# A change to a kernel

A Trainium2 kernel in raw Bass. Each change is traced through the code before it is run; then its result is given, and at the end why.

## The inputs

From the reference program:

~~~python
kernel_name = 'mk_conv_attn_hybrid_d2_conv_nchw512_r2_a7524b'
~~~

The reference program's inputs, by name, type and shape:

~~~text
x: float32 [2, 256, 32, 32]
L0_conv_norm_w: float32 [256]
L0_conv_norm_b: float32 [256]
L0_conv_wq: float32 [256, 256]
L0_conv_bq: float32 [256]
L0_conv_wk: float32 [256, 256]
L0_conv_bk: float32 [256]
L0_conv_wv: float32 [256, 256]
L0_conv_bv: float32 [256]
L0_conv_wp: float32 [256, 256]
L0_conv_bp: float32 [256]
L1_attn_Wq: float32 [256, 256]
L1_attn_bq: float32 [256]
L1_attn_Wk: float32 [256, 256]
L1_attn_bk: float32 [256]
L1_attn_Wv: float32 [256, 256]
L1_attn_bv: float32 [256]
L1_attn_Wo: float32 [256, 256]
L1_attn_bo: float32 [256]
L1_ffn_Wg: float32 [256, 8]
L1_ffn_bg: float32 [8]
L1_ffn_W1: float32 [8, 256, 384]
L1_ffn_b1: float32 [8, 384]
L1_ffn_W2: float32 [8, 384, 256]
L1_ffn_b2: float32 [8, 256]
~~~

## The kernel

This version passes the check below. Parts that the changes do not touch are left out, as marked.

~~~python
from contextlib import ExitStack
import numpy as np
import concourse.bass as bass
from concourse import mybir
ALU = mybir.AluOpType
ACT = mybir.ActivationFunctionType
AX_X = mybir.AxisListType.X
F32 = mybir.dt.float32
F16 = mybir.dt.float16
U32 = mybir.dt.uint32
U8 = mybir.dt.uint8
P = 128
B = 2
C = 256
CC = C // P
N = 1024
NT = N // P
HALF = N // 2
QUARTER = N // 4
HEADS = 8
# ... lines 21 to 24 left out
E = 8
H = 384
HC = H // P
T = B * N
TT = T // P
TILES = 2 * TT + E - 1
# ... lines 31 to 33 left out
SPEC_SCALE = 1.0 / 32
# ... lines 35 to 84 left out
def conv_attn_moe_kernel(nc, g, out):
    with ExitStack() as ctx:
        def sb(name, shape, dt=F32):
            return ctx.enter_context(nc.sbuf_tensor(name, shape, dt))
        def sem(name):
            return ctx.enter_context(nc.semaphore(name))
        def view(region, at_kb, dims, dt):
            size = int(np.prod(dims)) * (2 if dt == F32 else 1)
            flat = region[:, int(at_kb * 512):int(at_kb * 512) + size]
            if dt == F32:
                flat = flat.bitcast(F32)
            names = "abc"[:len(dims)]
            return flat.rearrange(f"p ({' '.join(names)}) -> p {' '.join(names)}", **dict(zip(names[1:], dims[1:]))) \
                if len(dims) > 1 else flat
# ... lines 99 to 110 left out
        ones = sb("ones", [1, P], F16)
# ... lines 112 to 118 left out
        late = sb("late", [P, 12 * 1024], F16)
        wraw = view(late, 0, [8, CC * C], F32)
        def raw(which, chunk):
            return wraw[:, which, chunk * C:(chunk + 1) * C]
        WQ, WK, WV, WP = range(4)
        prep = sb("prep", [P, 3 * 1024 + 256], F16)
        wpT = view(prep, 0, [CC, C], F32)
# ... lines 126 to 139 stand in the diff
        x_sb = [view(l0, 24 * b, [CC, N], F32) for b in range(B)]
        h = [[view(l0, 24 * b + 8 + 4 * i, [CC, N], F16) for i in range(2)] for b in range(B)]
        z = [[view(l0, 24 * b + 16 + 4 * i, [CC, N], F16) for i in range(2)] for b in range(B)]
        bn = sb("bn", [P, B * CC, 2, 6])
# ... lines 144 to 146 left out
        tiles = sb("tiles", [P, 8 * 1024], F16)
# ... lines 148 to 150 left out
        u = [sb(f"u_{i}", [P, 2, C], F16) for i in "hl"]
        sm = sb("sm", [P, 5, B * NT])
        part, top_of = sb("part", [P, 2, B * NT]), sb("top_of", [P, 2, B * NT])
        t1g = sb("t1", [P, B, NT, C + E])
        t1, t1_scores = t1g[:, :, :, 0:C], t1g[:, :, :, C:]
# ... lines 156 to 158 left out
        work = sb("work", [P, 8 * 1024], F16)
        h32 = view(work, 0, [2, N], F32)
        xn = view(work, 0, [NT, C], F32)
        xf32 = [view(work, 8, [NT, C], F32), view(tiles, 4, [NT, C], F32)]
        ub32 = view(work, 8, [C + 1], F32)[0:1, :]
        xf = [view(work, 4 * i, [NT, C], F16) for i in range(2)]
# ... lines 165 to 177 stand in the diff
        by_sum = sb("by_sum", [BH, BH])
        w32 = cs[:, :, :].rearrange("p a b -> p (a b)")
        wh = bp_all[:, :].rearrange("p (n x) -> p n x", n=4)
        wh_raw = sb("wh_raw", [P, NT * BH])
        Y32 = [view(late, 0, [NT, C], F32), view(late, 16, [NT, C], F32)]
        cx32 = [view(late, 8, [CC, N], F32), view(tiles, 0, [CC, N], F32)]
        yn = val
        ehalf = [view(tiles, 8, [CC, 3 * QUARTER], F32), view(work, 0, [CC, 3 * QUARTER], F32)]
        RING, FIRST = [], {}
# ... lines 187 to 190 left out
        def step_fills(n):
# ... lines 192 to 200 left out
            if n == 13:
                ring("woWg", 1, "V")
            if n in (14, 15):
                ring(f"D0_{n - 14}", 2, "V", 1)
        for args in [("gn0", 1, "V"), ("wpT", 1, "V"), ("gn0", 1, "V"), ("A", 1, "V", 1), ("small", 1, "V"),
                     ("UW", 1, "V", 1), ("G0_0", 2, "V", 1), ("G0_1", 2, "V", 1)]:
            ring(*args)
# ... lines 208 to 215 stand in the diff
            if f < len(PREP_BANKS):
                return PREP_BANKS[f]
            if f < PHASE2:
                return VALUE_BANK if RING[f][2][0] == "U" else EXTRA_BANK
# ... lines 220 to 222 left out
        def bank(f):
            return ps[:, bank_of(f), :]
# ... lines 225 to 228 left out
        filled, v_taken, a_taken, high_made = sem("filled"), sem("v_taken"), sem("a_taken"), sem("high_made")
        sums_full, sums_taken = sem("sums_full"), sem("sums_taken")
        def fills(name):
            return [f for f, (_, _, n) in enumerate(RING) if n == name]
        def wait_taken(eng, f):
            eng.wait_ge(v_taken if RING[f][0] == "V" else a_taken, taken_count(f))
        s_full, s_exp = sem("s_full"), sem("s_exp")
        x_in = [sem(f"x_in{q}") for q in range(B * CC)]
        w_in, aw_in, small_in, late_in, const_in, fwd_in = sem("w_in"), sem("aw_in"), sem("small_in"), sem("late_in"), sem("const_in"), sem("fwd_in")
        inv32_in = sem("inv32_in")
        rows_ready, mean_ready, spread_ready, affine_ready = sem("rows_ready"), sem("mean_ready"), sem("spread_ready"), sem("affine_ready")
        h32_ready, h0_high, h0_low, h1_high, h1_low = sem("h32_ready"), sem("h0_high"), sem("h0_low"), sem("h1_high"), sem("h1_low")
        bias_ready, p_high, p_low, u_ready = sem("bias_ready"), sem("p_high"), sem("p_low"), sem("u_ready")
        var_ready, rstd_ready, xf32_ready, xf_high, xf_ready = (sem(n) for n in ("var_ready", "rstd_ready", "xf32_ready", "xf_high", "xf_ready"))
# ... lines 243 to 249 stand in the diff
        out_sem = sem("out_sem")
        consts_made = sem("consts_made")
        ACTV = nc.scalar.activation
        V, PL, PE = nc.vector, nc.gpsimd, nc.tensor
        xrows = nc.dram_tensor("token_rows_dram", (T, C), F32).ap()
        yrows = nc.dram_tensor("expert_rows_dram", (2 * T + TILES * P, C), F32).ap()
# ... lines 256 to 262 stand in the diff
        numbers = inv32[:, :].bitcast(F16)[:, 0:P * TT + TILES * 2 * TT]
        row_number = numbers[:, 0:P * TT].rearrange("p (r q) -> p r q", q=TT)
        tile_number = numbers[:, P * TT:].rearrange("p (t q) -> p t q", q=2 * TT)
        iota_tile, spare_row = route_f32[:, 0:TILES], route_f32[:, TILES:2 * TILES]
        thresholds, scan_mask = route_f32[:, 2 * TILES:2 * TILES + TT], route_f32[:, 2 * TILES + TT:]
        wg_sb = sb("wg_sb", [P, CC, E])
# ... lines 269 to 271 left out
        experts = view(l0, 0, [E, 2 * CC * H], F32)
        first_16 = view(l0, 0, [E, 4 * CC * H], F16)
        stage = [view(prep, 0, [CC * H], F32), view(prep, 3, [CC * H], F32), view(late, 19, [CC * H], F32)]
# ... lines 275 to 281 stand in the diff
        cum = small_b[:, P + 4 * TT:P + 4 * TT + 4 * E].rearrange("p (k e) -> p k e", k=4)
        rt = view(work, 0, [5, TT * E], F32)
        oh = view(work, 3, [3, TT * E], F16)
        oh32 = view(work, 4, [2, TT * E], F32)
        slot = view(work, 5, [3, 2 * TT], F32)
        slot16 = view(work, 5.375, [2, 2 * TT], F16)
        slot_u = view(work, 5.5, [3, 2 * TT], F32).bitcast(U32)
# ... lines 289 to 304 left out
        wg_in, ffn_in, b1_in, b2_in = sem("wg_in"), sem("ffn_in"), sem("b1_in"), sem("b2_in")
        stage_in, we_high, we_low = [sem(f"stage_in{i}") for i in range(3)], sem("we_high"), sem("we_low")
        w2_in, row_out = sem("w2_in"), sem("row_out")
        gate_ready, gexp_ready, choice_ready, perm_part, idx_ready, where_ready = (
            sem(n) for n in ("gate_ready", "gexp_ready", "choice_ready", "perm_part", "idx_ready", "where_ready"))
        gates_ready = sem("gates_ready")
        OUT_PAIRS = ((0, 1), (2, 3), (4, 5), (6,), (7,))
        hot_weighed = sem("hot_weighed")
        gathered = [sem(f"gathered{k}") for k in range(6)]
        scattered = [sem(f"scattered{k}") for k in range(4)]
        x_turned, x_high_made, x_taken, hid_full, gelu_done, y_full, y_taken = (
            sem(n) for n in ("x_turned", "x_high_made", "x_taken", "hid_full", "gelu_done", "y_full", "y_taken"))
        y_in = [[sem(f"y{c + 1}_in{q}") for q in range(8)] for c in range(2)]
        combined, out_turned, out_taken, last_taken = sem("combined"), sem("out_turned"), sem("out_taken"), sem("last_taken")
# ... lines 319 to 324 left out
        def _(sp):
            for b in range(B):
                for k in range(CC):
                    sp.dma_start(x_sb[b][:, k, :], g["x"][b].rearrange("(k p) a b -> k p (a b)", p=P)[k]).then_inc(x_in[b * CC + k], 16)
                if b == 0:
                    sp.dma_start(const[:, :], g["const_f32"]).then_inc(const_in, 16)
                    for n, name in enumerate(["L0_conv_norm_w", "L0_conv_norm_b", "L0_conv_bq", "L0_conv_bk", "L0_conv_bv"]):
                        sp.dma_start(cols[:, n, :], g[name].rearrange("(k p) -> p k", p=P), allow_slow_non_contiguous=True).then_inc(small_in, 16)
# ... lines 333 to 339 stand in the diff
                sp.dma_start(b1_sb[:, E - 1 - e, :], g["L1_ffn_b1"][e].rearrange("(k p) -> p k", p=P), allow_slow_non_contiguous=True).then_inc(b1_in, 16)
            def first_load(e):
                if e >= 3:
                    sp.wait_ge(we_low, e - 2)
                sp.dma_start(stage[e % 3].rearrange("p (k h) -> p k h", k=CC),
# ... lines 345 to 352 left out
            sp.wait_ge(u_ready, B * NT)
            sp.dma_start(const16, g["const_f16"]).then_inc(ffn_in, 16)
            sp.dma_start(route_f32, g["route_f32"]).then_inc(ffn_in, 16)
# ... lines 356 to 359 left out
            sp.wait_ge(spec_ready, B)
            for e in range(E):
                sp.dma_start(b2_all[:, E - 1 - e, :], g["L1_ffn_b2"][e].partition_broadcast(P)).then_inc(b2_in, 16)
            wait_taken(sp, FIRST["I1"] + 3)
            sp.dma_start(numbers, g["numbers_f16"]).then_inc(ffn_in, 16)
            for b in range(B):
                sp.wait_ge(yn_ready, b + 1)
                sp.dma_start(xrows.rearrange("(p j) c -> p j c", p=P)[:, b * NT:(b + 1) * NT, :], yn[b][:, :, :]).then_inc(row_out, 16)
            for c in range(2):
                for k in range(4):
                    sp.wait_ge(scattered[k], 16 * len(range(k, TILES - 1 + c, 4)))
                for q in range(8):
                    sp.dma_start(ygot[c][:, 2 * q:2 * q + 2, :],
                                 yrows[c * T:(c + 1) * T, :].rearrange("(p j) c -> p j c", p=P)[:, 2 * q:2 * q + 2, :]).then_inc(y_in[c][q], 16)
            for pairs in OUT_PAIRS:
                b, of = pairs[0] // 4, slice(pairs[0] % 4 * 2 * P, (pairs[-1] % 4 + 1) * 2 * P)
                sp.wait_ge(out_taken, 1 + pairs[-1])
                if pairs[-1] == 7:
                    sp.wait_ge(last_taken, 1)
                sp.dma_start(out[b].rearrange("(k p) a b -> p k (a b)", p=P)[:, :, of], outT[:, b * CC:(b + 1) * CC, of]).then_inc(out_sem, 16)
            sp.wait_ge(out_sem, 16 * len(OUT_PAIRS))
        @block.gpsimd
        def _(pool):
# ... lines 383 to 389 stand in the diff
            pool.wait_ge(consts_made, 2)
            def group_root(b):
                wait_taken(pool, fills(f"gn{b}")[1])
# ... lines 393 to 395 left out
            PL.tensor_tensor(h[0][1][:, 0, :], h32[:, 0, :], h[0][0][:, 0, :], ALU.subtract).then_inc(h0_low, 1)
# ... lines 397 to 399 left out
            for n in range(B * NT):
                if n in (5, 6):
                    k = n - 5
                    pool.wait_ge(h1_high, k + 1)
                    PL.tensor_tensor(h[1][1][:, k, :], h32[:, k, :], h[1][0][:, k, :], ALU.subtract).then_inc(h1_low, 1)
                for half in range(2):
                    s = slice(half * HALF, (half + 1) * HALF)
                    pool.wait_ge(p_high, 2 * n + half + 1)
                    if n >= 2:
                        pool.wait_ge(sums_full, n - 1)
                    PL.tensor_tensor(Pt[1][:, n % 2, s], prob[:, n % 2, s], Pt[0][:, n % 2, s], ALU.subtract).then_inc(p_low, 1)
                if n == 1:
                    group_root(1)
# ... lines 413 to 421 stand in the diff
            cross_products(0)
            cross_products(1)
            rstd(2)
# ... lines 425 to 439 left out
        def _(act):
# ... lines 441 to 446 left out
            def make_high(f, dst, src, **kw):
                act.wait_ge(filled, f + 1)
                ACTV(dst, src, ACT.Identity, **kw).then_inc(high_made, 1)
            def take(f, dst, src, **kw):
                act.wait_ge(filled, f + 1)
                ACTV(dst, src, ACT.Identity, **kw).then_inc(a_taken, 1)
# ... lines 453 to 455 left out
            def normalise(b):
# ... lines 457 to 459 left out
                for k in range(CC):
                    q = b * CC + k
                    ACTV(h32[:, k, :], x_sb[b][:, k, :], ACT.Identity, bias=gn[:, 7, q:q + 1],
                         scale=gn[:, 6, q:q + 1]).then_inc(h32_ready, 1)
            def z_high(b, m, halves=range(2)):
                wait_taken(act, FIRST["small"])
# ... lines 466 to 472 left out
            def xf_hi(b):
                for i, part in enumerate((slice(0, 4), slice(4, 8))):
                    act.wait_ge(xf32_ready, 2 * b + i + 1)
                    ACTV(xf[0][:, part, :], xf32[b][:, part, :], ACT.Identity).then_inc(xf_high, 1)
# ... lines 477 to 483 left out
            def delays():
                act.wait_ge(peak_ready, 1)
                ACTV(dspace[2][0:BH, :], dspace[0][0:BH, :], ACT.Exp, bias=top[:, 16:17], scale=1.0 / (N * DK)).then_inc(exp_ready, 1)
            def first_high(e):
                act.wait_ge(stage_in[e % 3], 16 * (e // 3 + 1))
# ... lines 489 to 494 stand in the diff
                    last = ACTV(yn[b][:, j, :], t1[:, b, j, :], ACT.Identity, bias=trs[b][:, 2, j:j + 1], scale=trs[b][:, 1, j:j + 1])
                last.then_inc(yn_ready, 1)
            def turned_tokens(b, parts=range(4)):
                for k in parts:
                    f = fills(f"YT{b}")[k]
                    take(f, tT[b][:, :, k * 2 * P:(k + 1) * 2 * P], bank(f).rearrange("p (k t) -> p k t", k=CC))
# ... lines 501 to 507 left out
            for n in range(B * NT):
# ... lines 509 to 521 left out
                for half in range(2):
                    s = slice(half * HALF, (half + 1) * HALF)
                    ACTV(prob[:, n % 2, s], psS[:, s], ACT.Exp, bias=sm[:, 2, n:n + 1], accum_out=part[:, half, n:n + 1]).then_inc(s_exp, 1)
                if n >= 2:
                    act.wait_ge(sums_full, n - 1)
                for half in range(2):
                    s = slice(half * HALF, (half + 1) * HALF)
                    act.wait_ge(s_exp, 2 * n + half + 1)
                    ACTV(Pt[0][:, n % 2, s], prob[:, n % 2, s], ACT.Identity).then_inc(p_high, 1)
                if n == 3:
                    normalise(1)
                if n in (4, 5):
                    act.wait_ge(h32_ready, CC + n - 3)
                    ACTV(h[1][0][:, n - 4, :], h32[:, n - 4, :], ACT.Identity).then_inc(h1_high, 1)
                if n in (6, 7):
                    z_high(1, n - 6, range(1, 2))
                if n == 11:
# ... lines 539 to 555 stand in the diff
            first_high(3)
# ... lines 557 to 568 stand in the diff
            ACTV(gt[:, 1, :], gt[:, 0, :], ACT.Exp).then_inc(gexp_ready, 1)
            ACTV(part[:, 0, 0:1], half_neg[:, 0:1], ACT.Gelu)
            act.wait_ge(b1_in, 16 * E)
            act.wait_ge(where_ready, 1)
            for i in range(TILES + 1):
                if i < TILES:
# ... lines 575 to 577 left out
                    ACTV(xT[:, i % 2, 0, :], psx[i % 2], ACT.Identity).then_inc(x_high_made, 1)
# ... lines 579 to 589 left out
            for q in range(8):
                act.wait_ge(out_turned, q + 1)
                ks = slice(0, 1 if q == 7 else CC)
                ACTV(out_part(q)[:, ks, :], out_bank(q)[:, ks, :], ACT.Identity).then_inc(out_taken, 1)
        @block.vector
        def _(dve):
            steps = [0]
            def step(ins):
                steps[0] += 1
                ins.then_inc(v_step, 1)
                dve.wait_ge(v_step, steps[0])
            def full(f):
                dve.wait_ge(filled, f + 1)
            def low(f, dst, src, hi, scalar=1.0, op0=ALU.mult):
                full(f)
                dve.wait_ge(high_made, high_count(f))
                V.scalar_tensor_tensor(out=dst, in0=src, scalar=scalar, in1=hi, op0=op0, op1=ALU.subtract).then_inc(v_taken, 1)
            V.memset(ones[:, :], 1.0)
            step(V.memset(dc_row[:, :], 0.0))
            V.memset(dc_row[:, 0:1], float(N)).then_inc(rows_ready, 1)
# ... lines 610 to 617 left out
            def group_mean(b):
# ... lines 619 to 621 left out
                V.tensor_copy(gn[:, 1, q], bank(f)[:, 0:CC]).then_inc(v_taken, 1)
# ... lines 623 to 626 left out
            def group_affine(b):
# ... lines 628 to 630 left out
                V.tensor_scalar(gn[:, 5, q], bank(f)[:, 0:CC], EPS_CONV, None, ALU.add).then_inc(v_taken, 1)
# ... lines 632 to 663 left out
            def attn_weight_low(w):
                f = FIRST[f"attnW{w}"]
                if w == 3:
                    full(f)
                    V.tensor_copy(woW[:, :, 0:C], bank(f).rearrange("p (k c) -> p k c", k=CC)).then_inc(v_taken, 1)
# ... lines 669 to 676 left out
            def score_max(n):
                wait_taken(dve, FIRST[f"U{n}"])
                r = uT[:, n % 2, C:C + 1]
                for half in range(2):
                    dve.wait_ge(s_full, 2 * n + half + 1)
# ... lines 682 to 685 left out
                V.tensor_tensor(sm[:, 2, n:n + 1], r, sm[:, 1, n:n + 1], ALU.subtract).then_inc(bias_ready, 1)
            def weigh_values(n):
# ... lines 688 to 693 left out
                V.scalar_tensor_tensor(out=u[1][:, n % 2, :], in0=uT[:, n % 2, 0:C], scalar=sm[:, 4, n:n + 1],
                                       in1=u[0][:, n % 2, :], op0=ALU.mult, op1=ALU.subtract).then_inc(u_ready, 1)
            def take_tokens(b):
                dve.wait_ge(sums_full, NT * (b + 1))
                for j in range(0, NT, 2):
                    V.tensor_tensor(t1[:, b, j:j + 2, :], psV[:, j:j + 2, :],
                                    bp_all[:, :].unsqueeze(1).to_broadcast([P, 2, C]), ALU.add).then_inc(sums_taken, 1)
                dve.wait_ge(sums_taken, (NT // 2) * (b + 1))
# ... lines 702 to 726 left out
            def xf_low(b):
                for i, part in enumerate((slice(0, 4), slice(4, 8))):
                    dve.wait_ge(xf_high, 2 * b + i + 1)
                    V.tensor_tensor(xf[1][:, part, :], xf32[b][:, part, :], xf[0][:, part, :], ALU.subtract).then_inc(xf_ready, 1)
            def x_low(b, m, parts=range(2)):
                for k in parts:
# ... lines 733 to 750 stand in the diff
                both = spec[:, :, :].rearrange("p i (a x) -> p i a x", x=BH)[:, :, :, b * HEADS:(b + 1) * HEADS]
                m = pair_mask[:, :, 0:HEADS]
                step(V.tensor_tensor(masked, m, ii, ALU.mult))
                V.tensor_tensor(both[:, 0], rr, masked, ALU.add)
                V.tensor_tensor(rest, ii, masked, ALU.subtract)
                step(V.tensor_tensor(cross, ir, ri, ALU.subtract))
                step(V.tensor_tensor(crossed_m, m, cross, ALU.mult))
                V.tensor_tensor(both[:, 1], crossed_m, rest, ALU.add).then_inc(spec_ready, 1)
            def first_low(e):
                dve.wait_ge(we_high, e + 1)
                V.tensor_tensor(first_16[:, E - 1 - e, CC * H:2 * CC * H], stage[e % 3], first_16[:, E - 1 - e, 0:CC * H], ALU.subtract).then_inc(we_low, 1)
# ... lines 762 to 767 stand in the diff
                step(V.tensor_copy(ev[:, 0, :], bank(fe)[hs, QUARTER:512]))
                V.tensor_tensor(ep[:, 0, :], ev[:, 0, :], bank(fe)[hs, 0:QUARTER], ALU.add)
                V.tensor_tensor(ep[:, 1, :], ev[:, 0, :], bank(fe)[hs, 0:QUARTER], ALU.subtract).then_inc(v_taken, 1)
# ... lines 771 to 775 left out
                V.tensor_tensor(corr[:, HALF:N], ep.rearrange("p a b -> p (a b)"), bank(fo)[hs, :], ALU.subtract).then_inc(v_taken, 1)
                wait_taken(dve, fo)
                step(V.max(top[:, 0:8], corr))
                V.tensor_scalar(top[:, 16:17], top[:, 0:1], -1.0 / (N * DK), None, ALU.mult).then_inc(peak_ready, 1)
# ... lines 780 to 786 left out
            def w_fold():
# ... lines 788 to 798 left out
                V.tensor_tensor(wT[1][:, :], fd, wT[0][:, :], ALU.subtract).then_inc(v_taken, 1)
            def gate_weights():
                f = FIRST["wgm"]
                full(f)
                V.tensor_tensor(wg_sb[:, :, :], wg_sb[:, :, :], bank(f)[:, 0:E].unsqueeze(1).to_broadcast([P, CC, E]), ALU.subtract).then_inc(v_taken, 1)
# ... lines 804 to 816 stand in the diff
                V.tensor_scalar(wh_raw[:, :], bank(f)[:, 0:NT * BH], SPEC_SCALE, None, ALU.mult).then_inc(v_taken, 1)
                wait_taken(dve, f)
                pairs = wh_raw[:, :].rearrange("p (a i x) -> p a i x", i=2, x=BH)
# ... lines 820 to 824 left out
            def apply_delays(b, halves=(1, 0)):
# ... lines 826 to 832 left out
                for half in halves:
# ... lines 834 to 840 left out
                    V.tensor_tensor(yr, rr, ii, ALU.subtract)
                    step(V.tensor_tensor(ir, vi, wide(last_turn, a), ALU.mult))
                    V.tensor_tensor(yi, ri, ir, ALU.add).then_inc(y_ready[b], 1)
            def inverse_even(b):
# ... lines 845 to 851 stand in the diff
                wait_taken(dve, f)
            def inverse_odd(b):
                for m in range(CC):
                    f = fills(f"I{b}")[CC + m]
                    full(f)
                    ee = ehalf[b][:, m, QUARTER:HALF + QUARTER]
                    first = V.tensor_tensor(cx32[b][:, m, 0:HALF], ee, bank(f), ALU.add)
                    if m == 1:
                        first.then_inc(cx_half, 1)
                    V.tensor_tensor(cx32[b][:, m, HALF:N], ee, bank(f), ALU.subtract).then_inc(v_taken, 1)
            def add_attention(b):
                for j in range(NT):
                    f = fills(f"O{b}")[j]
                    full(f)
                    V.scalar_tensor_tensor(out=t1g[:, b, j, :], in0=bank(f)[:, 0:C + E], scalar=1.0 / (N * SPEC_SCALE),
                                           in1=t1g[:, b, j, :], op0=ALU.mult, op1=ALU.add).then_inc(v_taken, 1)
                    if j:
# ... lines 869 to 876 stand in the diff
                wait_taken(dve, f)
            def gate_order(b):
                js = slice(b * NT, (b + 1) * NT)
                step(V.tensor_tensor(sc[:, js, :], t1_scores[:, b], trs[b][:, 1, :].unsqueeze(2).to_broadcast([P, NT, E]), ALU.mult))
                step(V.tensor_tensor(sc[:, js, :], sc[:, js, :], bg_all[:, :].unsqueeze(1).to_broadcast([P, NT, E]), ALU.add))
# ... lines 882 to 891 left out
            def route():
                chosen, count, upto, off, prods = (rt[:, k, :] for k in range(5))
                step(V.tensor_copy(chosen, gidx[:, :, :].rearrange("p j e -> p (j e)")))
                V.tensor_tensor(gt[:, 0, :], mx[:, :, 1], mx[:, :, 0], ALU.subtract).then_inc(gate_ready, 1)
# ... lines 896 to 919 left out
                last.then_inc(v_taken, 1)
# ... lines 921 to 927 left out
                V.tensor_tensor(onehot_t, hot, token_from_1.unsqueeze(1).to_broadcast([P, TILES, 2 * TT]), ALU.mult).then_inc(hot_weighed, 1)
                for q in range(0, 2 * TT, 8):
                    V.tensor_tensor(onehot_p[:, :, q:q + 8], row_number[:, :, 0:8],
                                    slot16[:, 0, q:q + 8].unsqueeze(1).to_broadcast([P, P, 8]), ALU.is_equal).then_inc(perm_part, 1)
# ... lines 932 to 960 left out
            def take_gathered(s):
                dve.wait_ge(x_high_made, s + 1)
                V.tensor_tensor(xT[:, s % 2, 1, :], psx[s % 2], xT[:, s % 2, 0, :], ALU.subtract).then_inc(x_taken, 1)
# ... lines 964 to 986 left out
            for n in range(B * NT + 1):
# ... lines 988 to 1001 left out
                if n == NT:
                    dve.wait_ge(late_in, 16 * 6)
# ... lines 1004 to 1007 left out
                    token_norm(0)
                if n == 11:
                    fold_tokens(0)
# ... lines 1011 to 1016 stand in the diff
                    x_low(0, n - 14)
            take_tokens(1)
            token_stats(1)
            token_norm(1)
            fold_tokens(1)
            xf_low(1)
            cross_spectrum(0, (0,))
# ... lines 1024 to 1038 stand in the diff
            delay_weights()
            apply_delays(0)
            apply_delays(1, (1,))
            inverse_even(0)
# ... lines 1043 to 1063 left out
        def _(pe):
            at = [0]
            def fill(name):
                f = at[0]
                at[0] += 1
                assert RING[f][2] == name
                if PHASE2 + 2 <= f < PHASE2 + 4:
                    pe.wait_ge(s_exp, 2 * B * NT)
                elif PHASE2 + 4 <= f < PHASE2 + 8:
                    pe.wait_ge(sums_taken, (NT // 2) * B)
                elif before_in_bank(f) is not None:
                    wait_taken(pe, before_in_bank(f))
                return bank(f)
# ... lines 1077 to 1084 left out
            def keep_busy(dst, n):
                for _ in range(n):
                    PE.matmul(dst, qkvW[0][:, 0, 0:P], qkvW[0][:, 0, 0:512], start=True, stop=True)
            def hl(pair, *ix):
                return tuple(t[ix] for t in pair)
            S = slice(None)
            def group_means(b):
                pe.wait_ge(mean_ready, b + 1)
                PE.matmul(fill(f"gn{b}")[:, 0:CC], blockdiag, mv[:, b * CC:(b + 1) * CC, 0], start=True, stop=True).then_inc(filled, 1)
            def group_spreads(b):
                pe.wait_ge(spread_ready, b + 1)
                PE.matmul(fill(f"gn{b}")[:, 0:CC], blockdiag, gn[:, 4, b * CC:(b + 1) * CC], start=True, stop=True).then_inc(filled, 1)
            def attn_weight(w):
# ... lines 1098 to 1103 left out
                last.then_inc(filled, 1)
# ... lines 1105 to 1137 left out
            def project_values(n):
# ... lines 1139 to 1142 left out
                product(fill(f"U{n}")[:, 0:C + 1], [(hl(h[b], S, k, slice(i * P, (i + 1) * P)), hl(UW, S, k, S)) for k in range(CC)],
                        [(ones[:, :], t[:, 0:C + 1]) for t in ub]).then_inc(filled, 1)
            def scores(n):
                b, i = n // NT, n % NT
                if i == 0:
                    wait_taken(pe, FIRST[f"G{b}_1"] + 1)
                for half in range(2):
                    if n >= 1:
                        pe.wait_ge(s_exp, 2 * n - 1 + half)
                    product(psS[:, half * 512:(half + 1) * 512],
                            [(hl(z[b], S, k, slice(i * P, (i + 1) * P)), hl(h[b], S, k, slice(half * 512, (half + 1) * 512))) for k in range(CC)]).then_inc(s_full, 1)
            def residual(b):
                if b:
                    pe.wait_ge(sums_taken, (NT // 2) * b)
                else:
                    wait_taken(pe, FIRST["UW"])
# ... lines 1159 to 1175 left out
            def odd_spectrum(b, m):
# ... lines 1177 to 1179 left out
                product(fill(f"D{b}_{m}"), [(hl(xf, S, k, cs_), tuple(odd(t, k) for t in fwd)) for k in range(4)]).then_inc(filled, 1)
            def even_spectra(b, m):
# ... lines 1182 to 1187 left out
                last.then_inc(filled, 1)
            def project(b):
                pe.wait_ge(late_in, 16 * 6)
                wait_taken(pe, FIRST[f"D{b}_1"] + 1)
                for j in range(NT):
                    for lo, n in ((0, 512), (512, 256)):
                        more = [(dc_row[:, :], qkv_row[:, lo:lo + n])] if j == 6 else []
                        product(fill(f"Q{b}")[:, 0:n], [(hl(xhat, S, k, slice(j * P, (j + 1) * P)), hl(qkvW, S, k, slice(lo, lo + n))) for k in range(CC)],
                                more).then_inc(filled, 1)
            def correlate():
# ... lines 1198 to 1203 left out
                for which in range(2):
                    for k in range(2):
                        last = PE.matmul(dst[0:BH, which * QUARTER:(which + 1) * QUARTER], sp_(4 + 2 * which + k),
                                         even(inv32, which, k), start=(k == 0), stop=(k == 1))
                last.then_inc(filled, 1)
                dst = fill("C")
                for k in range(4):
# ... lines 1211 to 1218 stand in the diff
                dst = fill("W")
                keep_busy(dst, 8)
                wait_taken(pe, FIRST["T"])
                for j in range(NT):
# ... lines 1223 to 1229 left out
                last.then_inc(filled, 1)
            def inverse(b):
                for m in range(CC):
# ... lines 1233 to 1235 left out
                    pe.wait_ge(y_ready[b], 1)
# ... lines 1237 to 1240 left out
                    last.then_inc(filled, 1)
                for m in range(CC):
                    dst = fill(f"I{b}")
                    pe.wait_ge(y_ready[b], 2)
                    for k in range(4):
# ... lines 1246 to 1252 stand in the diff
                        pe.wait_ge(cx_half, b + 1)
                    if j == NT // 2:
# ... lines 1255 to 1267 stand in the diff
                last.then_inc(filled, 1)
            def gate(b, half):
                wait_taken(pe, FIRST["wgm"])
                wait_taken(pe, fills(f"YT{b}")[2 * half + 1])
                dst = fill(f"gate{b}")
                for j in range(NT // 2):
                    at_token = (half * NT // 2 + j) * P
                    for k in range(CC):
                        last = PE.matmul(dst[:, j * E:(j + 1) * E], tT[b][:, k, at_token:at_token + P], wg_sb[:, k, :],
                                         start=(k == 0), stop=(k == CC - 1))
# ... lines 1278 to 1284 stand in the diff
                last.then_inc(filled, 1)
            def gate_columns():
                wait_taken(pe, FIRST["wgm"])
# ... lines 1288 to 1296 stand in the diff
                if s >= 2:
                    pe.wait_ge(x_taken, s - 1)
                for k in range(CC):
                    last = PE.transpose(psx[s % 2][:, k * P:(k + 1) * P], gx[:, s % 6, k * P:(k + 1) * P], ident)
# ... lines 1301 to 1345 left out
            last.then_inc(filled, 1)
# ... lines 1347 to 1373 left out
                if n in (14, 15):
                    even_spectra(0, n - 14)
            sum_values(B * NT - 1)
# ... lines 1377 to 1390 stand in the diff
            out_project(0)
            out_project(1)
            pe.wait_ge(ffn_in, 48)
            dst = fill("rank")
            keep_busy(dst, 14)
            pe.wait_ge(choice_ready, 1)
            PE.matmul(dst[:, 0:TT * E], before, oh[:, 2, :], start=True, stop=True)
            PE.matmul(dst[:, TT * E:2 * TT * E], all_ones, oh[:, 2, :], start=True, stop=True).then_inc(filled, 1)
# ... lines 1399 to 1407 left out
            last.then_inc(filled, 1)
# ... lines 1409 to 1416 left out
            for i in range(TILES + RESULT_LAG):
                if i < TILES:
                    turn_gathered(i)
                first = hidden(i - 1) if 0 <= i - 1 < TILES else iter(())
# ... lines 1421 to 1466 left out
~~~

## The check

Each version is built for the chip and then run in the instruction-level simulator with its race detector on. The run must end, and the outputs must be finite and agree with the reference within bounds. A version can fail by a data race, a semaphore race, a deadlock, NaN or inf, wrong values, a read of memory that it has not written, or a refusal by the build. The simulator fills memory that was never written with NaN and refuses most reads of bytes that still belong to an earlier tile.

## Change 1, to the kernel above

~~~diff
--- before.py
+++ after.py
@@ -126,14 +126,13 @@
         A = [view(prep, 2 + i, [CC, C], F16) for i in range(2)]
         UW = [view(prep, 4 + 1.25 * i, [CC, C + 1], F16) for i in range(2)]
         gq = sb("gq", [P, CC])
-        ub = [sb(f"ub_{i}", [1, C + E], F16) for i in "hl"]
+        ub = [sb(f"ub_{i}", [1, C + 1], F16) for i in "hl"]
         qkvW = [sb(f"qkvW_{i}", [P, CC, 3 * C], F16) for i in "hl"]
         woW = sb("woW", [P, CC, C + E])
         cols = sb("cols", [P, 5, CC])
         NW, NB, BQ, BK, BV = range(5)
         bp_all = sb("bp_all", [P, C])
-        bo_row = sb("bo_row", [1, C + E])
-        bo_col = sb("bo_col", [P, CC])
+        bo_all = sb("bo_all", [P, C])
         qkv_row = view(late, 16, [3 * C], F32)[0:1, :]
         bg_all = sb("bg_all", [P, E])
         l0 = sb("l0", [P, 24 * 1024], F16)
@@ -165,13 +164,14 @@
         xhat = [view(work, 8 + 4 * i, [CC, N], F16) for i in range(2)]
         fold = [view(l0, 16, [4, C], F32), view(tiles, 0, [4, C], F32)]
         prod = [[view(r, 4 * i, [4, C], F32) for i in range(2)] for r in (late, work)]
+        CROSS_PARTS = (((0, 2), (2, 4)), ((0, 2), (2, 3), (3, 4)))
         cross_pool = [[view(late, 8 + 4 * i, [4, C], F32) for i in range(2)], [view(tiles, 4 * i, [4, C], F32) for i in range(2)]]
         delayed = [view(work, 4 * i, [4, C], F32) for i in range(4)]
         qk = sb("qk", [P, NT, 2 * C])
         val = [sb(f"val{b}", [P, NT, C]) for b in range(B)]
         cs = sb("cs", [P, 10, 4 * HEADS])
         spec = sb("spec", [P, 2, 4 * BH])
-        dspace = [view(tiles, 4 * i, [N], F32) for i in range(4)]
+        dspace = [view(tiles, 0, [N], F32), view(tiles, 4, [N], F32), view(work, 8, [N], F32)]
         even32 = view(work, 0, [4, QUARTER], F32)
         top = sb("top", [BH, 24])
         wT = [sb(f"wT_{i}", [P, NT * BH], F16) for i in "hl"]
@@ -208,8 +208,8 @@
         for n in range(B * NT):
             step_fills(n)
         PHASE2 = len(RING)
-        for args in [("Q0", 2 * NT, "A"), ("D1_0", 2, "V", 1), ("D1_1", 2, "V", 1), ("Q1", 2 * NT, "A"), ("YT0", 4, "A"), ("YT1", 4, "A"),
-                     ("C", 2, "V"), ("gate0", 2, "V"), ("gate1", 2, "V"), ("T", 1, "V"), ("W", 1, "V"), ("I0", 4, "V"), ("I1", 4, "V"),
+        for args in [("Q0", 2 * NT, "A"), ("D1_0", 2, "V", 1), ("D1_1", 2, "V", 1), ("YT0", 4, "A"), ("Q1", 2 * NT, "A"), ("YT1", 4, "A"),
+                     ("gate0", 1, "V"), ("C", 2, "V"), ("gate0", 1, "V"), ("gate1", 2, "V"), ("T", 1, "V"), ("W", 1, "V"), ("I0", 4, "V"), ("I1", 4, "V"),
                      ("O0", 8, "V"), ("O1", 8, "V"), ("rank", 1, "V"), ("perm", 1, "V")]:
             ring(*args)
         def bank_of(f):
@@ -243,7 +243,8 @@
         spec_ready, peak_ready, exp_ready, weight_ready = (sem(n) for n in ("spec_ready", "peak_ready", "exp_ready", "weight_ready"))
         y_ready, cx_half = [sem(f"y_ready{b}") for b in range(B)], sem("cx_half")
         shift_ready = sem("shift_ready")
-        yn_ready, bo_high, bo_ready = sem("yn_ready"), sem("bo_high"), sem("bo_ready")
+        yn_ready, biased = sem("yn_ready"), sem("biased")
+        even_ready = sem("even_ready")
         crossed = sem("crossed")
         v_step = sem("v_step")
         root_ready = sem("root_ready")
@@ -256,7 +257,6 @@
         late_consts = uT[:, :, :].rearrange("p a c -> p (a c)")
         small_a, small_b = (u[i][:, :, :].rearrange("p a c -> p (a c)").bitcast(F32) for i in range(2))
         const16 = late_consts[:, 0:P + TT].bitcast(F16)
-        bo16 = [t[:, 0:C + E] for t in ub]
         before, all_ones = (const16[:, k * P:(k + 1) * P] for k in range(2))
         token_from_1 = const16[:, 2 * P:]
         route_f32 = late_consts[:, P + TT:P + TT + 2 * TILES + TT + E * TT]
@@ -275,7 +275,7 @@
         expert_bytes = l0[:, :].bitcast(U8)
         EXPERT_BYTES = 4 * 2 * CC * H
         RESULT_LAG = 3
-        tT = [view(late, 8 * b, [CC, N], F32) for b in range(B)]
+        tT = [view(tiles, 8, [CC, N], F32), view(late, 8, [CC, N], F32)]
         sc, mx = (small_a[:, k * P:(k + 1) * P].rearrange("p (j e) -> p j e", e=E) for k in range(2))
         gidx = small_b[:, 0:P].bitcast(U32).rearrange("p (j e) -> p j e", e=E)
         gt = small_b[:, P:P + 4 * TT].rearrange("p (k j) -> p k j", k=4)
@@ -333,7 +333,6 @@
             for i, name in enumerate(["fwd_hi", "fwd_lo"]):
                 sp.dma_start(fwd[i][:, :], g[name]).then_inc(fwd_in, 16)
             sp.dma_start(wg_sb[:, :, :], g["L1_ffn_Wg"].rearrange("(k p) e -> p k e", p=P)).then_inc(wg_in, 16)
-            sp.dma_start(bo_col[:, :], g["L1_attn_bo"].rearrange("(k p) -> p k", p=P), allow_slow_non_contiguous=True).then_inc(wg_in, 16)
             sp.dma_start(inv32[:, :], g["inv_f32"]).then_inc(inv32_in, 16)
             sp.wait_ge(sums_full, B * NT)
             for e in range(E):
@@ -383,7 +382,7 @@
             PL.memset(half_neg[:, :], -0.5).then_inc(consts_made, 1)
             PL.memset(mean_of_all[:, :], 1.0 / C).then_inc(consts_made, 1)
             pool.dma_start(bp_all[:, :], g["L0_conv_bp"].partition_broadcast(P)).then_inc(late_in, 16)
-            pool.dma_start(bo_row[:, 0:C], g["L1_attn_bo"].rearrange("(a n) -> a n", a=1)).then_inc(late_in, 16)
+            pool.dma_start(bo_all[:, :], g["L1_attn_bo"].partition_broadcast(P)).then_inc(late_in, 16)
             pool.dma_start(bg_all[:, :], g["L1_ffn_bg"].partition_broadcast(P)).then_inc(late_in, 16)
             for n, name in enumerate(["bq", "bk", "bv"]):
                 pool.dma_start(qkv_row[:, n * C:(n + 1) * C], g[f"L1_attn_{name}"].rearrange("(a n) -> a n", a=1)).then_inc(late_in, 16)
@@ -413,9 +412,9 @@
                 if n == 9:
                     rstd(0)
             def cross_products(b):
-                for half in range(2):
-                    wait_taken(pool, fills(f"Q{b}")[NT * (half + 1) - 1])
-                    a = slice(2 * half, 2 * half + 2)
+                for first, last in CROSS_PARTS[b]:
+                    wait_taken(pool, fills(f"Q{b}")[4 * last - 2])
+                    a = slice(first, last)
                     for n, (qi, ki) in enumerate([(1, 0), (0, 1)]):
                         PL.tensor_tensor(cross_pool[b][n][:, a, :], qk[:, qi::2, 0:C][:, a, :], qk[:, ki::2, C:2 * C][:, a, :], ALU.mult).then_inc(crossed, 1)
             rstd(1)
@@ -489,6 +488,11 @@
                 if e == 0:
                     act.wait_ge(sums_full, B * NT)
                 ACTV(first_16[:, E - 1 - e, 0:CC * H], stage[e % 3], ACT.Identity).then_inc(we_high, 1)
+            def even_copies(b):
+                for m in range(CC):
+                    f = fills(f"I{b}")[m]
+                    act.wait_ge(filled, f + 1)
+                    ACTV(ehalf[b][:, m, 0:QUARTER], bank(f)[:, QUARTER:512], ACT.Identity).then_inc(even_ready, 1)
             def normal_rows(b):
                 act.wait_ge(shift_ready, b + 1)
                 for j in range(NT):
@@ -539,17 +543,12 @@
                     xf_hi(0)
                 if n in (14, 15):
                     x_high(0, n - 14, range(1, 2))
-            def out_bias_high():
-                act.wait_ge(late_in, 16 * 6)
-                act.wait_ge(filled, FIRST[f"U{B * NT - 1}"] + 1)
-                wait_taken(act, FIRST["woWg"])
-                ACTV(bo16[0], bo_row[:, :], ACT.Identity, scale=N * SPEC_SCALE).then_inc(bo_high, 1)
             take_qkv(0, range(6))
             xf_hi(1)
             take_qkv(0, range(6, NT))
-            out_bias_high()
             x_high(1, 0)
             x_high(1, 1)
+            turned_tokens(0)
             for e in range(3):
                 first_high(e)
             take_qkv(1, range(5))
@@ -557,12 +556,12 @@
             take_qkv(1, range(5, 7))
             first_high(4)
             take_qkv(1, range(7, NT))
-            turned_tokens(0)
-            first_high(5)
             turned_tokens(1)
-            for e in range(6, E):
+            for e in range(5, E):
                 first_high(e)
             delays()
+            even_copies(0)
+            even_copies(1)
             normal_rows(0)
             normal_rows(1)
             act.wait_ge(gate_ready, 1)
@@ -733,18 +732,20 @@
                     f = FIRST[f"D{b}_{m}"] + k
                     s = slice(k * 512, (k + 1) * 512)
                     low(f, xhat[1][:, m, s], bank(f), xhat[0][:, m, s])
-            def cross_spectrum(b, halves=range(2)):
-                for half in halves:
-                    wait_taken(dve, fills(f"Q{b}")[NT * (half + 1) - 1])
-                    a, ah = slice(2 * half, 2 * half + 2), slice(2 * half * HEADS, (2 * half + 2) * HEADS)
+            def cross_spectrum(b, parts):
+                for part in parts:
+                    first, last = CROSS_PARTS[b][part]
+                    made = 2 * (len(CROSS_PARTS[0]) * b + part)
+                    wait_taken(dve, fills(f"Q{b}")[4 * last - 2])
+                    a, ah = slice(first, last), slice(first * HEADS, last * HEADS)
                     for n, (qi, ki) in enumerate([(0, 0), (1, 1)]):
                         pr = prod[b][n][:, a, :]
                         step(V.tensor_tensor(pr, qk[:, qi::2, 0:C][:, a, :], qk[:, ki::2, C:2 * C][:, a, :], ALU.mult))
                         V.tensor_reduce(cs[:, n, ah], pr.rearrange("p a (h d) -> p (a h) d", d=DK), AX_X, ALU.add)
                     for n in range(2):
-                        dve.wait_ge(crossed, 4 * b + 2 * half + n + 1)
+                        dve.wait_ge(crossed, made + n + 1)
                         last = V.tensor_reduce(cs[:, 2 + n, ah], cross_pool[b][n][:, a, :].rearrange("p a (h d) -> p (a h) d", d=DK), AX_X, ALU.add)
-                if 1 not in halves:
+                if parts[-1] != len(CROSS_PARTS[b]) - 1:
                     return
                 step(last)
                 rr, ii, ir, ri, masked, rest, cross, crossed_m = (cs[:, n, :].rearrange("p (a h) -> p a h", h=HEADS) for n in range(8))
@@ -762,6 +763,7 @@
             def delays():
                 hs = slice(0, BH)
                 corr, left, weight = (t[hs, :] for t in dspace[0:3])
+                gate_take(0, (0,))
                 fe, fo = FIRST["C"], FIRST["C"] + 1
                 ev, ep = even32[hs, 0:2, :], even32[hs, 2:4, :]
                 full(fe)
@@ -804,13 +806,10 @@
             def gate_columns():
                 f = FIRST["woWg"]
                 full(f)
-                V.tensor_copy(woW[:, :, C:], bank(f)[:, 0:CC * E].rearrange("p (k e) -> p k e", e=E))
-                dve.wait_ge(late_in, 16 * 6)
-                V.tensor_copy(bo_row[:, C:], bank(f)[0:1, CC * E:(CC + 1) * E]).then_inc(v_taken, 1)
-            def out_bias_low():
-                dve.wait_ge(bo_high, 1)
-                V.scalar_tensor_tensor(out=bo16[1], in0=bo_row[:, :], scalar=N * SPEC_SCALE, in1=bo16[0],
-                                       op0=ALU.mult, op1=ALU.subtract).then_inc(bo_ready, 1)
+                V.tensor_copy(woW[:, :, C:], bank(f)[:, 0:CC * E].rearrange("p (k e) -> p k e", e=E)).then_inc(v_taken, 1)
+            def add_out_bias(b):
+                for part in (slice(0, 4), slice(4, 8)):
+                    V.tensor_tensor(t1[:, b, part, :], t1[:, b, part, :], bo_all[:, :].unsqueeze(1).to_broadcast([P, 4, C]), ALU.add).then_inc(biased, 1)
             def delay_weights():
                 f = FIRST["W"]
                 full(f)
@@ -845,7 +844,7 @@
                 for m in range(CC):
                     f = fills(f"I{b}")[m]
                     full(f)
-                    step(V.tensor_copy(ehalf[b][:, m, 0:QUARTER], bank(f)[:, QUARTER:512]))
+                    dve.wait_ge(even_ready, CC * b + m + 1)
                     e0 = ehalf[b][:, m, 0:QUARTER]
                     V.tensor_tensor(ehalf[b][:, m, QUARTER:HALF], e0, bank(f)[:, 0:QUARTER], ALU.add)
                     V.tensor_tensor(ehalf[b][:, m, HALF:HALF + QUARTER], e0, bank(f)[:, 0:QUARTER], ALU.subtract).then_inc(v_taken, 1)
@@ -869,8 +868,9 @@
                         wait_taken(dve, fills(f"O{b}")[j - 1])
                         V.bn_stats(tst[b][:, j - 1, :], t1[:, b, j - 1, :])
                 wait_taken(dve, f)
-            def gate_take(b):
-                for half, f in enumerate(fills(f"gate{b}")):
+            def gate_take(b, halves=range(2)):
+                for half in halves:
+                    f = fills(f"gate{b}")[half]
                     full(f)
                     V.tensor_copy(t1_scores[:, b, half * NT // 2:(half + 1) * NT // 2, :],
                                   bank(f)[:, 0:NT // 2 * E].rearrange("p (j e) -> p j e", e=E)).then_inc(v_taken, 1)
@@ -1011,6 +1011,7 @@
                     gate_weights()
                 if n == 13:
                     gate_columns()
+                    add_out_bias(0)
                 if n == 12:
                     xf_low(0)
                 if n in (14, 15):
@@ -1024,15 +1025,15 @@
             x_low(1, 0)
             x_low(1, 1)
             cross_spectrum(0, (1,))
-            out_bias_low()
             for e in range(2):
                 first_low(e)
+            add_out_bias(1)
             cross_spectrum(1, (0,))
             for e in range(2, 5):
                 first_low(e)
-            cross_spectrum(1, (1,))
+            cross_spectrum(1, (1, 2))
             delays()
-            gate_take(0)
+            gate_take(0, (1,))
             gate_take(1)
             w_fold()
             first_low(7)
@@ -1211,8 +1212,9 @@
                     last = PE.matmul(dst[0:BH, :], sp_(k), odd(inv32, k), start=(k == 0), stop=(k == 3))
                 last.then_inc(filled, 1)
             def weight_spectrum():
+                dst = fill("T")
+                keep_busy(dst, 6)
                 pe.wait_ge(weight_ready, 1)
-                dst = fill("T")
                 for j in range(NT):
                     last = PE.matmul(dst[:, j * BH:(j + 1) * BH], dspace[1][0:BH, j * P:(j + 1) * P], by_sum[:, :], start=True, stop=True)
                 last.then_inc(filled, 1)
@@ -1246,7 +1248,6 @@
                         last = PE.matmul(dst, Y32[b][:, k, m * P:(m + 1) * P], odd(inv32, k), start=(k == 0), stop=(k == 3))
                     last.then_inc(filled, 1)
             def out_project(b):
-                pe.wait_ge(bo_ready, 1)
                 for j in range(NT):
                     if j == 0:
                         wait_taken(pe, FIRST[f"I{b}"] + 2)
@@ -1255,13 +1256,11 @@
                         wait_taken(pe, FIRST[f"I{b}"] + 3)
                     dst = fill(f"O{b}")[:, 0:C + E]
                     for k in range(CC):
-                        PE.matmul(dst, cx32[b][:, k, j * P:(j + 1) * P], woW[:, k, :], start=(k == 0), stop=False)
-                    for i, row in enumerate(bo16):
-                        last = PE.matmul(dst, ones[:, :], row, start=False, stop=(i == 1))
+                        last = PE.matmul(dst, cx32[b][:, k, j * P:(j + 1) * P], woW[:, k, :], start=(k == 0), stop=(k == CC - 1))
                     last.then_inc(filled, 1)
             def turn_tokens(b, k):
                 dst = fill(f"YT{b}")
-                pe.wait_ge(sums_taken, (NT // 2) * b + k + 1)
+                pe.wait_ge(biased, 2 * b + k // 2 + 1)
                 for m in range(CC):
                     for a in range(2):
                         last = PE.transpose(dst[:, m * 2 * P + a * P:m * 2 * P + (a + 1) * P], t1[:, b, 2 * k + a, m * P:(m + 1) * P], ident)
@@ -1278,7 +1277,7 @@
                 last.then_inc(filled, 1)
             def gate_means():
                 pe.wait_ge(consts_made, 2)
-                pe.wait_ge(wg_in, 32)
+                pe.wait_ge(wg_in, 16)
                 dst = fill("wgm")
                 for k in range(CC):
                     last = PE.matmul(dst[:, 0:E], mean_of_all[:, :], wg_sb[:, k, :], start=(k == 0), stop=(k == CC - 1))
@@ -1288,9 +1287,7 @@
                 dst = fill("woWg")
                 for m in range(CC):
                     for o in range(CC):
-                        PE.matmul(dst[:, m * E:(m + 1) * E], raw(7, o)[:, m * P:(m + 1) * P], wg_sb[:, o, :], start=(o == 0), stop=(o == CC - 1))
-                for o in range(CC):
-                    last = PE.matmul(dst[0:1, CC * E:(CC + 1) * E], bo_col[:, o:o + 1], wg_sb[:, o, :], start=(o == 0), stop=(o == CC - 1))
+                        last = PE.matmul(dst[:, m * E:(m + 1) * E], raw(7, o)[:, m * P:(m + 1) * P], wg_sb[:, o, :], start=(o == 0), stop=(o == CC - 1))
                 last.then_inc(filled, 1)
             def turn_gathered(s):
                 pe.wait_ge(gathered[s % 6], 16 * (s // 6 + 1))
@@ -1377,14 +1374,16 @@
             project(0)
             spectra(1, 0)
             spectra(1, 1)
+            for k in range(4):
+                turn_tokens(0, k)
             project(1)
-            for b in range(B):
-                for k in range(4):
-                    turn_tokens(b, k)
+            for k in range(4):
+                turn_tokens(1, k)
+            gate(0, 0)
             correlate()
-            for b in range(B):
-                for half in range(2):
-                    gate(b, half)
+            gate(0, 1)
+            gate(1, 0)
+            gate(1, 1)
             weight_spectrum()
             inverse(0)
             inverse(1)
~~~

### Trace

1. Hunks in order.
   - `ub` shrinks to `C + 1`. `bo_row` and `bo_col` go, and `bo_all` [P, C] arrives.
   - `CROSS_PARTS` is added. `dspace` keeps three views: tiles 0-4, tiles 4-8 and work 8-12 KB.
   - The ring moves YT0 before Q1 and splits gate0 around C.
   - Semaphores `biased` and `even_ready` are added; `bo_high` and `bo_ready` go. `bo16` goes.
   - `tT` becomes tiles 8-16 and late 8-16 KB.
   - The `bo_col` DMA goes; the `bo_all` DMA replaces the `bo_row` one.
   - Pool `cross_products` and DVE `cross_spectrum` work by parts.
   - ACT gains `even_copies`, loses `out_bias_high` and reorders `turned_tokens` and `first_high`.
   - DVE gains `add_out_bias`, splits `gate_take`, and `inverse_even` waits on `even_ready`.
   - PE drops the bias rows, waits on `biased`, lowers `wg_in` to 16, adds `keep_busy` in T and reorders its calls.

2. Bias data. `late_in` still receives six DMAs: `bp_all`, `bo_all`, `bg_all` and three `qkv_row`. `dve.wait_ge(late_in, 16 * 6)` at n == NT precedes `add_out_bias(0)` at n == 13, so `bo_all` is loaded. `wg_in` has one remaining increment of 16, and `gate_means` waits for 16. The printed `ub` reader uses `t[:, 0:C + 1]`, which fits the smaller tile.

3. Bias values. Formerly the row was scaled by `N * SPEC_SCALE` and `add_attention` multiplied it by the inverse. Now it is added unscaled to t1. The scores formerly took bo·Wg through `bo_row[:, C:]`; now `turn_tokens` transposes the biased t1, so `gate` includes that term. `token_norm` for each batch is issued earlier on DVE, so attention still sees the unbiased token. `turn_tokens` waits `2 * b + k // 2 + 1`: k=0 gives 1, k=3 gives 2, and b=1, k=3 gives 4. `add_out_bias` makes two increments per batch, in that order. The counts agree.

4. Ring order. PE calls Q0 ×16, D1_0 ×2, D1_1 ×2, YT0 ×4, Q1 ×16, YT1 ×4, gate0, C ×2, gate0, gate1 ×2, T, W. This equals the new list. ACT takes Q0, YT0, Q1, YT1 in that order. DVE takes gate0[0] inside `delays`, then the two C fills, gate0[1] and gate1, then T in `w_fold`. The taken counts keep their meaning.

5. Cross parts. Two Q fills exist per `j`, a chunk of the spectrum, the first holding columns 0:512 (Q and K). For `last`=2 the awaited fill is 6, the Q/K fill of j=3; for 3 it is 10 (j=5); for 4 it is 14 (j=7). Fill 7 or 15 holds only values, which this product does not read. `crossed` for b=0 reaches 4. For b=1, `made` is 4, 6, 8, and Pool increments 5..10. Each wait meets its own product. `cross_spectrum(1, (1, 2))` ends with part 2, so the tail runs once.

6. Does tT[0] in tiles 8-16 meet xf32[1] in tiles 4-12? ACT takes YT0 after `x_high(1, *)`, hence after the D1 spectra, which consume `xf` made by `xf_low(1)`. The wait inside the spectra is left out, but PE needs both `xf` parts there. Its later neighbour ehalf[0], tiles 8-14, is written only after an I0 fill, which PE issues after both gate0 halves. tT[1] in late 8-16 follows `first_high(3)`, whose load needs `we_low` 1, after DVE has read cross_pool[0]. dspace[2] in work 8-12 replaces xhat[0] after the C fills, hence after `project(1)`. No collision shows there.

7. Cycles. `add_out_bias(1)` follows `first_low(0)` and `first_low(1)`, which need `first_high(0)` and `(1)`; those need only YT0, released by the early `add_out_bias(0)`. `first_high(3)` needs `we_low` 1, and `first_high(7)` needs 5, provided by `first_low(4)` before `delays`. Since DVE must take I1 before O0 in ring order, ACT waiting for I1 before `normal_rows(0)` closes no cycle.

8. `even_copies`. The old `step(V.tensor_copy(ehalf[b][:, m, 0:QUARTER], ...))` ran on DVE, in program order with every other DVE use of that memory. Now ACT writes as soon as `act.wait_ge(filled, f + 1)` passes. For b=0 the target is tiles 8-14, closed in step 6. For b=1 the target is `view(work, 0, [CC, 3 * QUARTER], F32)`: m=0 writes bytes 0-1 KB of work, and m=1 writes 3-4 KB.

9. Who else uses work 0-4 KB then? `delayed = [view(work, 4 * i, [4, C], F32) ...]`: delayed[0] is work 0-4 KB, four rows of 1 KB. `apply_delays` forms rr, ii, ir and ri on DVE for each half; the lines binding them are left out, but the four views named `delayed` match these four products. The main program prints `apply_delays(0)`, `apply_delays(1, (1,))`, `inverse_even(0)`. Half 0 of batch 1 must therefore be issued after `inverse_even(0)`, in left-out lines, because odd `inverse(1)` waits `y_ready[b]` 2.

10. Does anything hold ACT until that half 0 is finished? The I1 even fill waits `pe.wait_ge(y_ready[b], 1)`, met by half 1 alone. Its bank, with eight banks in rotation (the special cases cover PHASE2+2 to +7, and bank use before that is by wait), was last held by the fill eight earlier: I1[0] minus 8 is gate1[0] and I1[1] minus 8 is gate1[1], both taken before `w_fold`. PE program order only adds the odd I0 fills, which need `y_ready[0]` 2, from `apply_delays(0)`. ACT program order adds `even_copies(0)`. None of these waits on batch 1, half 0.

11. Does the half avoid the written bytes? If half 0 uses rows 0-1 of delayed[0], m=0 at 0-1 KB overlaps. If it uses rows 2-3, m=1 at 3-4 KB overlaps. So ACT's write to ehalf[1] and DVE's products for batch 1, half 0 touch the same bytes without an edge. The Trainium skill describes engines as independent processors, with unsynchronised access to one memory a hazard, so queue order on DVE does not hold ACT. The later `dve.wait_ge(even_ready, ...)` orders DVE reads after ACT, but not ACT after the earlier DVE use of `delayed`.

12. Remaining places. T's `keep_busy(dst, 6)` precedes transforms into the same bank on PE, and `start=True` overwrites it. `out_project` ends at `stop=(k == CC - 1)`. `even_ready` thresholds `CC * b + m + 1` run 1 to 4 and match ACT order. These close.

13. The fault found is the ACT write into ehalf[1] against DVE's `delayed` work area for batch 1, half 0. It rests partly on left-out lines for the exact views, but the printed waits provide no order. No earlier failure shows. The forecast is a data race in SBUF.

Verdict before the run: it fails with a data race (chance of passing: 21 in 100).

### Result

The version failed with a data race.

~~~text
RaceCondition: Single-core race (core 0)
WRITE(work) without proper synchronization with prior op READ(work) which is DVE instruction #373, but this WRITE is only synchronized with DVE instructions through #365.
Prior Instruction I-3076 : DVE TensorTensor wait:S[v_step]>=139 out=[dt.float32@late_set+4096:[[6144, 128], [512, 2], [1, 256]]] in=[dt.float32@work_set:[[4096, 128], [1, 512]], dt.float32@work_set+1024:[[4096, 128], [1, 512]]] op=AluOpType.subtract 
Current Instruction I-963 : ACT Activation wait:S[filled]>=99 out=[dt.float32@work_set:[[4096, 128], [1, 256]]] in=[dt.float32@ps_set+3328:[[4096, 128], [1, 256]], 0, 1, 0] func=ActivationFunctionType.Identity  update:S[even_ready]++1
~~~

## Trying a fix

Steps 8 to 11 found this fault. ACT's I-963 is `even_copies(1)`, m=0, admitted by `filled` 99; DVE's #373 reads work floats 0-511 and 1024-1535 for Y32[1], batch 1, half 0. The wait reaches #365 only; `y_ready[1]` at 2 supplies the missing edge.

~~~diff
--- before.py
+++ after.py
@@ -562,4 +562,5 @@
             delays()
             even_copies(0)
+            act.wait_ge(y_ready[1], 2)
             even_copies(1)
             normal_rows(0)
~~~

Half 0 of batch 1 ends with the second increment of `y_ready[1]`, after its reads of `delayed`, so ACT's writes follow them. `even_copies(0)` still comes first, so `inverse_even(0)` is not starved. A deadlock would need `inverse_even(1)` before that half in left-out lines, which the shared work bytes make unlikely. A second hidden race, most likely in `out_project` or the rows after it, is the remaining risk. Chance of passing: 87 in 100.

The patched version passed the check.

The run confirms the added edge: the reported race is gone and no later fault appears, though the patched version was not run on a chip. The wait cures the fault. It gives up only the overlap of `even_copies(1)` with batch 1, half 0; the copies stay on ACT. `even_copies(0)` writes tiles 8-9 and 11-12 KB, away from `delayed`, and needs no such wait. The forecast's place for `inverse_even(1)` was a guess at left-out lines; the pass bears it out, since in the other order DVE would wait for `even_ready` 3 while ACT waits for `y_ready[1]` 2.

## Why change 1 failed

The deciding rule is in the Trainium skill's page "Trainium Architecture — The Big Picture": engines run in parallel and only semaphores order them. Before the change the copy was a DVE instruction, issued in the same stream after the `delayed` products and behind the wait in `step(V.tensor_tensor(ir, ...))`, which covers the earlier read of `rr` and `ii`, and its own `step` ordered what followed. By the same rule a chip is exposed too: ACT could overwrite products not yet consumed. Whether a chip's values come out wrong was not tried.

The trace in hindsight. Steps 9 to 11 decided it. The message settles step 11's open choice: half 0 uses rows 0-1 of `delayed[0]`, so the m=0 copy overlaps. Step 9's binding of the four products and the later half-0 call rested on left-out lines; the message's operands and instruction numbers fit both. Step 10's eight-bank rotation also rested on left-out lines, and neither the message nor the pass of the patched version settles it. Step 7's "those need only YT0" is too strong: `first_high` also waits for its load through `stage_in` and, for `e == 0`, for `sums_full`; the pass of the patched version shows that neither closes a cycle.

To carry over. When an instruction moves from one engine to another, list every tile aliased to its destination and check that the new engine's waits cover, directly or through other engines, the last earlier use of those bytes. A wait on the copy's source, here a PSUM fill released by the first of two halves, does not cover the second half's use of the destination.
